# First layer norm regrouped into four-block batches shared by Vector, Scalar and GpSimd, and the weight loads moved to the sync queue

A Trainium2 kernel in raw Bass, reviewed for correctness before it was run.

## The reference

~~~python
import numpy as np
import jax
import jax.numpy as jnp
def _softmax(x, axis=-1):
    return jax.nn.softmax(x, axis=axis)
def _gelu(x):
    return jax.nn.gelu(x, approximate=True)
def _silu(x):
    return jax.nn.silu(x)
def _sigmoid(x):
    return jax.nn.sigmoid(x)
def _layernorm(x, axis=-1, eps=1e-05):
    m = jnp.mean(x, axis=axis, keepdims=True)
    v = jnp.var(x, axis=axis, keepdims=True)
    return (x - m) / jnp.sqrt(v + eps)
def _scatter_add(tgt, idx, src, axis=0):
    return tgt.at[idx].add(src)
def _segment_sum(src, seg, n):
    return jax.ops.segment_sum(src, seg, n)
kernel_name = 'mk_adj_preln_d2_adj_r2_453fcd'
def setup_inputs(seed: int=0):
    np.random.seed(seed)
    _w = jnp.asarray
    def _rec_inputs():
        import jax
        import jax.numpy as jnp
        _gk = jax.random.key(seed)
        x = -0.000929 + 1 * jax.random.normal(jax.random.fold_in(_gk, 1), (8192, 64), jnp.float32)
        _a = jax.random.bernoulli(jax.random.fold_in(_gk, 2), 0.000488281, (8192, 8192))
        _a = jnp.logical_or(_a, jnp.eye(8192, dtype=bool))
        _af = _a.astype(jnp.float32)
        _af = _af * jax.random.uniform(jax.random.fold_in(_gk, 3), (8192, 8192), jnp.float32, 0.05, 1)
        adj = _af
        return (x, adj)
    x, adj = _rec_inputs()
    def _L0_gnn_setup():
        import jax, jax.numpy as jnp
        import numpy as np
        N = 8192
        IN_C = 64
        OUT_C = 64
        key = jax.random.key(seed)
        k1, k2, k3 = jax.random.split(key, 3)
        x = jax.random.normal(k1, (N, IN_C), dtype=jnp.float32)
        adj = jax.random.uniform(k2, (N, N), dtype=jnp.float32)
        scale = jnp.sqrt(6.0 / (IN_C + OUT_C))
        weight = jax.random.uniform(k3, (IN_C, OUT_C), dtype=jnp.float32, minval=-scale, maxval=scale)
        return {'x': x, 'adj': adj, 'weight': weight}
    _L0_gnn_all = _L0_gnn_setup()
    _L0_gnn_in = {k: v for k, v in _L0_gnn_all.items() if k in ('weight',)}
    del _L0_gnn_all
    def _L1_gnn_setup():
        import jax, jax.numpy as jnp
        import numpy as np
        N, D = (6144, 64)
        def _ggc(x, adj, W, wih, whh, bih, bhh):
            m = adj @ (x @ W)
            gi = m @ wih.T + bih
            gh = x @ whh.T + bhh
            i_r, i_z, i_n = jnp.split(gi, 3, axis=-1)
            h_r, h_z, h_n = jnp.split(gh, 3, axis=-1)
            r = jax.nn.sigmoid(i_r + h_r)
            z = jax.nn.sigmoid(i_z + h_z)
            n = jnp.tanh(i_n + r * h_n)
            return (1.0 - z) * n + z * x
        key = jax.random.key(seed)
        ks = jax.random.split(key, 8)
        s = 1.0 / np.sqrt(D)
        return {'x': jax.random.normal(ks[0], (N, D), jnp.float32), 'adj': jax.random.uniform(ks[1], (N, N), jnp.float32), 'W1': jax.random.normal(ks[2], (D, D), jnp.float32) * s, 'wih1': jax.random.normal(ks[3], (3 * D, D), jnp.float32) * s, 'whh1': jax.random.normal(ks[4], (3 * D, D), jnp.float32) * s, 'bih1': jnp.zeros((3 * D,), jnp.float32), 'bhh1': jnp.zeros((3 * D,), jnp.float32), 'W2': jax.random.normal(ks[5], (D, D), jnp.float32) * s, 'wih2': jax.random.normal(ks[6], (3 * D, D), jnp.float32) * s, 'whh2': jax.random.normal(ks[7], (3 * D, D), jnp.float32) * s, 'bih2': jnp.zeros((3 * D,), jnp.float32), 'bhh2': jnp.zeros((3 * D,), jnp.float32)}
    _L1_gnn_all = _L1_gnn_setup()
    _L1_gnn_in = {k: v for k, v in _L1_gnn_all.items() if k in ('W1', 'wih1', 'whh1', 'bih1', 'bhh1', 'W2', 'wih2', 'whh2', 'bih2', 'bhh2')}
    del _L1_gnn_all
    return {'x': x, 'adj': adj, 'L0_gnn_weight': _L0_gnn_in['weight'], 'L1_gnn_W1': _L1_gnn_in['W1'], 'L1_gnn_wih1': _L1_gnn_in['wih1'], 'L1_gnn_whh1': _L1_gnn_in['whh1'], 'L1_gnn_bih1': _L1_gnn_in['bih1'], 'L1_gnn_bhh1': _L1_gnn_in['bhh1'], 'L1_gnn_W2': _L1_gnn_in['W2'], 'L1_gnn_wih2': _L1_gnn_in['wih2'], 'L1_gnn_whh2': _L1_gnn_in['whh2'], 'L1_gnn_bih2': _L1_gnn_in['bih2'], 'L1_gnn_bhh2': _L1_gnn_in['bhh2']}
def reference(x, adj, L0_gnn_weight, L1_gnn_W1, L1_gnn_wih1, L1_gnn_whh1, L1_gnn_bih1, L1_gnn_bhh1, L1_gnn_W2, L1_gnn_wih2, L1_gnn_whh2, L1_gnn_bih2, L1_gnn_bhh2):
    import jax
    import jax.numpy as jnp
    def _L0_gnn_ref(x, adj, weight):
        import jax, jax.numpy as jnp
        import numpy as np
        N = 8192
        IN_C = 64
        OUT_C = 64
        agg = adj @ x
        return agg @ weight
    def _L1_gnn_ref(x, adj, W1, wih1, whh1, bih1, bhh1, W2, wih2, whh2, bih2, bhh2):
        import jax, jax.numpy as jnp
        import numpy as np
        N, D = (6144, 64)
        def _ggc(x, adj, W, wih, whh, bih, bhh):
            m = adj @ (x @ W)
            gi = m @ wih.T + bih
            gh = x @ whh.T + bhh
            i_r, i_z, i_n = jnp.split(gi, 3, axis=-1)
            h_r, h_z, h_n = jnp.split(gh, 3, axis=-1)
            r = jax.nn.sigmoid(i_r + h_r)
            z = jax.nn.sigmoid(i_z + h_z)
            n = jnp.tanh(i_n + r * h_n)
            return (1.0 - z) * n + z * x
        h = jax.nn.relu(_ggc(x, adj, W1, wih1, whh1, bih1, bhh1))
        return jax.nn.relu(_ggc(h, adj, W2, wih2, whh2, bih2, bhh2))
    h = jnp.maximum(_layernorm(x, axis=-1), 0.0)
    x = x + _L0_gnn_ref(h, adj, L0_gnn_weight)
    h = jnp.maximum(_layernorm(x, axis=-1), 0.0)
    x = x + _L1_gnn_ref(h, adj, L1_gnn_W1, L1_gnn_wih1, L1_gnn_whh1, L1_gnn_bih1, L1_gnn_bhh1, L1_gnn_W2, L1_gnn_wih2, L1_gnn_whh2, L1_gnn_bih2, L1_gnn_bhh2)
    return x
_drawn_inputs = setup_inputs
def setup_inputs(seed=0):
    import zlib
    import numpy as np
    out = dict(_drawn_inputs(seed))
    spreads = {'L1_gnn_bih1': (0.0, 0.613),
     'L1_gnn_bhh1': (0.0, 0.8),
     'L1_gnn_bih2': (0.0, 0.509),
     'L1_gnn_bhh2': (0.0, 0.748)}
    factors = {}
    for name, (base, spread) in spreads.items():
        noise = np.random.default_rng([zlib.crc32(name.encode()), seed]).standard_normal(out[name].shape)
        drawn = base * np.exp(spread * noise) if base else spread * noise
        out[name] = jnp.asarray(drawn.astype(out[name].dtype))
    for name, factor in factors.items():
        out[name] = (out[name] * factor).astype(out[name].dtype)
    return out
~~~

## The kernel before

This version passed the check below.

~~~python
import numpy as np
import concourse.bass as bass
from concourse import mybir
from concourse.alu_op_type import AluOpType as ALU
from contextlib import ExitStack
N, C = 8192, 64
P = 128
B = 512
NB = N // B
KT = B // P
QUAD = 4
NQ = NB // QUAD
RAW = 4
UNITS = 2
UW = KT * B // UNITS
SPL = 4
EPS = 1e-5
G = 4 * C
def build(nc, blocks, x, w0, w1, w2, wi1, wi2, wh1, wh2, ident_in, out):
    f32, f32r = mybir.dt.float32, mybir.dt.float32r
    ACT = mybir.ActivationFunctionType
    AX = mybir.AxisListType
    ctx = ExitStack()
    with ctx:
        def sb(name, shape, dt=f32):
            return ctx.enter_context(nc.sbuf_tensor(name, shape, dt))
        def pb(name, shape):
            return ctx.enter_context(nc.psum_tensor(name, shape, f32))
        def sem(name):
            return ctx.enter_context(nc.semaphore(name))
        ya = sb("ya", [P, NB, KT, 2 * C], f32r)
        yb = sb("yb", [P, NB, KT, 2 * C], f32r)
        part = sb("part", [P, NB, B])
        x1 = sb("x1", [P, NB, KT, C])
        hall = sb("hall", [P, NB, KT, C])
        raw = sb("raw", [P, RAW, UNITS, UW])
        hi = sb("hi", [P, SPL, UW], f32r)
        lo = sb("lo", [P, SPL, UW], f32r)
        w0s = sb("w0s", [P, C])
        w1s = sb("w1s", [C, C])
        w2s = sb("w2s", [C, C])
        wi = [sb("wi1s", [P, 3 * C]), sb("wi2s", [P, 3 * C])]
        wh = [sb("wh1s", [C + 2, G]), sb("wh2s", [C + 2, G])]
        ident = sb("ident", [P, P])
        mt = sb("mt", [P, B])
        ht = sb("ht", [C + 2, B])
        hs = sb("hs", [P, KT, C])
        dev = sb("dev", [P, KT, C])
        sq = sb("sq", [P, KT, C])
        st = sb("st", [P, 5, KT])
        rz = sb("rz", [P, KT, 2 * C])
        acc_a = pb("acc_a", [P, 2, B])
        acc_b = pb("acc_b", [P, 2, B])
        ps_g = pb("ps_g", [P, KT, G])
        ps_t = ps_g[:, :B // G, :].rearrange("p a b -> p (a b)")
        acc_c = pb("acc_c", [P, B])
        ps_y = pb("ps_y", [P, KT, P])
        loaded = [sem(f"loaded{s}") for s in range(RAW)]
        hi_ready = sem("hi_ready")
        lo_ready = sem("lo_ready")
        used = sem("used")
        consts_in = sem("consts_in")
        x_in = [sem("x_in_right"), sem("x_in_rest")]
        zeroed = sem("zeroed")
        ones_set = sem("ones_set")
        ln_step = sem("ln_step")
        var_ready = sem("var_ready")
        std_ready = sem("std_ready")
        h_ready = sem("h_ready")
        y1_hi = sem("y1_hi")
        y1_ready = sem("y1_ready")
        e1_mt = sem("e1_mt")
        e1_part = sem("e1_part")
        e1_agg = sem("e1_agg")
        e1_x1 = sem("e1_x1")
        e1_t = sem("e1_t")
        e1_ht = sem("e1_ht")
        e1_kept = sem("e1_kept")
        e1_y = sem("e1_y")
        e1_yhi = sem("e1_yhi")
        y2_ready = sem("y2_ready")
        g_old = sem("g_old")
        g_oldt = sem("g_oldt")
        g_oldht = sem("g_oldht")
        g_mt = sem("g_mt")
        g_part = sem("g_part")
        g_gates = sem("g_gates")
        g_rz = sem("g_rz")
        g_step = sem("g_step")
        g_narg = sem("g_narg")
        g_n = sem("g_n")
        g_h = sem("g_h")
        g_t = sem("g_t")
        g_ht = sem("g_ht")
        g_kept = sem("g_kept")
        g_y = sem("g_y")
        g_yhi = sem("g_yhi")
        y3_ready = sem("y3_ready")
        below_part = sem("below_part")
        stored = sem("stored")
        past_sp, past_dve, past_pool, past_pe = (sem(f"past_{e}") for e in ("sp", "dve", "pool", "pe"))
        block = ctx.enter_context(nc.Block())
        OTHERS = {1: [(2, 8)], 0: [(1, 12), (1, 8)]}
        def quads_of(sweep, s):
            if sweep == 1:
                two = [(q, 0) for q in range(s)]
                return two[:-1] + [(q, 0) for q in range(NQ - 1, s - 1, -1)] + two[-1:]
            if sweep == 2:
                two = [(q, 0) for q in range(NQ - 1, s, -1)]
                one, order = [(s, 0)] + OTHERS.get(s, []), []
                while len(one) > 1:
                    order, one = order + [one.pop(0), two.pop(0)], one
                return order + one + two
            return [(q, 0) for q in range(s, -1, -1)
                    if not any(q == q2 and s * QUAD <= QUAD * s2 + below < (s + 1) * QUAD
                               for s2 in OTHERS for q2, below in OTHERS[s2])]
        T2 = NB * NB
        T3 = T2 + sum(QUAD * QUAD * len(quads_of(2, s)) for s in range(NQ))
        T_END = T3 + sum(QUAD * QUAD * len(quads_of(3, s)) for s in range(NQ))
        def runs(sweep):
            t0 = {1: 0, 2: T2, 3: T3}[sweep]
            found = []
            for s in (range(NQ) if sweep == 1 else range(NQ - 1, -1, -1)):
                quads = quads_of(sweep, s)
                first, step = (QUAD * s, 1) if sweep == 1 else (QUAD * s + QUAD - 1, -1)
                cuts = [(first, QUAD)]
                if (sweep == 1 and s == 0) or (sweep > 1 and s == NQ - 1):
                    cuts = [(first, 1), (first + step, QUAD - 1)]
                if sweep == 2 and s == NQ - 1:
                    cuts = [(first, 1), (first - 1, 1), (first - 2, QUAD - 2)]
                if sweep == 2 and s == NQ - 2:
                    cuts = [(first, 1), (first - 1, QUAD - 1)]
                for a, n in cuts:
                    late = sweep == 2 and NB - QUAD - 1 <= a <= NB - 3
                    found.append((s, a, step, n, quads, t0, late))
                    t0 += n * len(quads) * QUAD
            return found
        def ks(q):
            return range(QUAD * q + QUAD - 1, QUAD * q - 1, -1)
        E1_TURNS = {"take": 2, "project": 1, "norm": 4, "root": 5, "h": 6, "turn": 5, "turned": 8, "y": 7, "y_halves": 10}
        def gru_turns(blocks_of_row):
            if blocks_of_row == QUAD:
                return {"old": 0, "take": 2, "sums": 1, "sigmoid": 3, "tanh": 4, "turn": 3, "turned": 5, "y": 4, "y_halves": 6}
            if blocks_of_row == 2 * QUAD:
                return {"old": 0, "take": 2, "sums": 1, "sigmoid": 4, "tanh": 5, "turn": 4, "turned": 6, "y": 5, "y_halves": 7}
            return {"old": 0, "take": 2, "sums": 1, "sigmoid": 4, "tanh": 5, "turn": 5, "turned": 7, "y": 6, "y_halves": 9}
        BELOW = QUAD * sum(len(x) for x in OTHERS.values())
        def below_before(s, o, quads, i):
            done = QUAD * sum(len(x) for s2, x in OTHERS.items() if s2 > s)
            return done + (o - QUAD * (NQ - 1 - s)) * len(OTHERS[s]) + sum(1 for _, below in quads[:i] if below)
        def over_rows(eng, sweep, body):
            for s, a, step, n, quads, t0, late in runs(sweep):
                o = a if sweep == 1 else NB - 1 - a
                if n == 1:
                    body(s, a, o, quads, t0, o == 0, late)
                else:
                    with eng.Fori(0, n) as r:
                        body(s, a + step * r, o + r, quads, t0 + r * (QUAD * len(quads)), False, late)
        @block.sync
        def _(sp):
            def load(row, k, t, m):
                sp.wait_ge(lo_ready, UNITS * (t + m + 1))
                sp.sem_inc(past_sp, 1)
                sp.dma_start(raw[:, m % RAW, :, :].rearrange("p u w -> p (u w)"), blocks[row, k, :, :]).then_inc(loaded[m % RAW], 16)
            for sweep in (1, 2, 3):
                def row_loads(s, row, o, quads, t, first, late):
                    m = 0
                    for q, below in quads:
                        for k in ks(q):
                            load(row + below, QUAD * q + m if first and sweep == 2 else k, t, m)
                            m += 1
                over_rows(sp, sweep, row_loads)
            sp.wait_ge(stored, 16 * NB)
        @block.scalar
        def _(act):
            act.dma_start(x1[:, NB - QUAD:, :, :], x[:, NB - QUAD:, :, :]).then_inc(x_in[0], 16)
            act.dma_start(x1[:, :NB - QUAD, :, :], x[:, :NB - QUAD, :, :]).then_inc(x_in[1], 16)
            for dst, src in ((w0s[:C, :], w0), (w0s[C:, :], w0), (w1s[:, :], w1), (w2s[:, :], w2),
                             (wi[0][:C, :], wi1), (wi[0][C:, :], wi1), (wi[1][:C, :], wi2), (wi[1][C:, :], wi2),
                             (wh[0][:, :], wh1), (wh[1][:, :], wh2), (ident[:, :], ident_in)):
                act.dma_start(dst, src).then_inc(consts_in, 16)
            def split(t, m):
                act.wait_ge(loaded[m % RAW], (t + m - m % RAW) * (16 // RAW) + 16)
                for u in range(UNITS):
                    slot = (UNITS * m + u) % SPL
                    act.wait_ge(used, UNITS * (t + m) + u + 1)
                    nc.scalar.copy(hi[:, slot, :], raw[:, m % RAW, u, :]).then_inc(hi_ready, 1)
            def root(e):
                act.wait_ge(var_ready, e + 1)
                nc.scalar.activation(st[:, 3, :], st[:, 2, :], ACT.Sqrt).then_inc(std_ready, 1)
            def transposed(src_sem, n, dst_sem):
                act.wait_ge(src_sem, n)
                nc.scalar.copy(ht[:C, :], ps_t[:C, :]).then_inc(dst_sem, 1)
            def row1(s, row, o, quads, t, first, late):
                m = 0
                for q, _ in quads:
                    for k in ks(q):
                        if first:
                            if m:
                                y1_hi_half(m - 1, NB - m)
                            split(t, m)
                            root(m)
                        else:
                            if m == E1_TURNS["take"]:
                                e1_part_save(o - 1, row - 1, t)
                            if m == E1_TURNS["root"]:
                                root(NB + o - 1)
                            if m == E1_TURNS["turned"]:
                                transposed(e1_t, o, e1_ht)
                            if m == E1_TURNS["y_halves"]:
                                e1_y_hi(o - 1, row - 1)
                            split(t, m)
                        m += 1
                if first:
                    y1_hi_half(NB - 1, 0)
            def y1_hi_half(m, k):
                act.wait_ge(h_ready, m + 1)
                nc.scalar.copy(ya[:, k, :, :C], hs[:, :, :]).then_inc(y1_hi, 1)
            def e1_part_save(e, prev, t):
                act.wait_ge(used, UNITS * t + SPL)
                nc.scalar.copy(part[:, prev, :], acc_b[:, prev % 2, :]).then_inc(e1_part, 1)
            def e1_y_hi(e, prev):
                act.wait_ge(e1_y, e + 1)
                nc.scalar.copy(yb[:, prev, :, :C], ps_y[:, :, :C]).then_inc(e1_yhi, 1)
            act.wait_ge(zeroed, 1)
            over_rows(act, 1, row1)
            def g_sig(e):
                act.wait_ge(g_gates, e + 1)
                nc.scalar.activation(rz[:, :, :], ps_g[:, :, :2 * C], ACT.Sigmoid).then_inc(g_rz, 1)
            def g_tanh(e):
                act.wait_ge(g_narg, e + 1)
                nc.scalar.activation(sq[:, :, :], sq[:, :, :], ACT.Tanh).then_inc(g_n, 1)
            def g_part_save(e, prev, t):
                act.wait_ge(g_mt, e + 1)
                nc.scalar.copy(part[:, prev, :], acc_a[:, prev % 2, :]).then_inc(g_part, 1)
            def g_y_hi(e, prev):
                act.wait_ge(g_y, e + 1)
                nc.scalar.copy(ya[:, prev, :, :C], ps_y[:, :, :C]).then_inc(g_yhi, 1)
            def gru_rows(sweep):
                def row(s, row_, o, quads, t, first, late):
                    ends = 2 if first else sweep
                    prev, e = (0, NB - 1) if first else (row_ + 1, o - 1 + NB * (sweep - 2))
                    turn = gru_turns(QUAD * len(quads))
                    for m in range(QUAD * len(quads) + 1):
                        if first and sweep == 2:
                            if m == 2:
                                e1_part_save(NB - 1, NB - 1, T2)
                                root(2 * NB - 1)
                                transposed(e1_t, NB, e1_ht)
                            if m == 3:
                                e1_y_hi(NB - 1, NB - 1)
                            if m == 4:
                                act.wait_ge(zeroed, 2)
                        else:
                            if late and m + QUAD == gru_turns(QUAD)["turned"]:
                                transposed(g_t, e, g_ht)
                            if late and m + QUAD == gru_turns(QUAD)["y_halves"]:
                                g_y_hi(e - 1, prev + 1)
                            if m == turn["take"]:
                                transposed(g_oldt, e + 1, g_oldht)
                                if ends == 2:
                                    g_part_save(e, prev, t)
                            if m == turn["sigmoid"]:
                                g_sig(e)
                            if m == turn["tanh"]:
                                g_tanh(e)
                            if ends == 2 and m == turn["turned"]:
                                transposed(g_t, e + 1, g_ht)
                            if ends == 2 and m == turn["y_halves"]:
                                g_y_hi(e, prev)
                        if m < QUAD * len(quads):
                            split(t, m)
                return row
            over_rows(act, 2, gru_rows(2))
            over_rows(act, 3, gru_rows(3))
            transposed(g_oldt, 2 * NB, g_oldht)
            g_sig(2 * NB - 1)
            g_tanh(2 * NB - 1)
        @block.vector
        def _(dve):
            dve.sem_inc(below_part, 1)
            dve.sem_inc(lo_ready, UNITS * RAW)
            nc.vector.memset(acc_b[:, :, :], 0.0).then_inc(zeroed, 1)
            nc.vector.memset(ht[C:, :], 1.0).then_inc(ones_set, 1)
            def split(t, m):
                for u in range(UNITS):
                    slot = (UNITS * m + u) % SPL
                    dve.wait_ge(hi_ready, UNITS * (t + m) + u + 1)
                    nc.vector.tensor_tensor(lo[:, slot, :], raw[:, m % RAW, u, :], hi[:, slot, :].bitcast(f32),
                                            ALU.subtract).then_inc(lo_ready, 1)
            LN_STEPS = 6
            def ln_first(e, row):
                def step(i, ins):
                    ins.then_inc(ln_step, 1)
                    dve.wait_ge(ln_step, e * LN_STEPS + i)
                step(1, nc.vector.tensor_reduce(st[:, 0, :], x1[:, row, :, :], AX.X, ALU.add))
                step(2, nc.vector.tensor_scalar(st[:, 1, :], st[:, 0, :], -1.0 / C, None, ALU.mult))
                step(3, nc.vector.tensor_tensor(dev[:, :, :], x1[:, row, :, :],
                                                st[:, 1, :].unsqueeze(2).to_broadcast([P, KT, C]), ALU.add))
                step(4, nc.vector.tensor_tensor(sq[:, :, :], dev[:, :, :], dev[:, :, :], ALU.mult))
                step(5, nc.vector.tensor_reduce(st[:, 0, :], sq[:, :, :], AX.X, ALU.add))
                nc.vector.tensor_scalar(st[:, 2, :], st[:, 0, :], 1.0 / C, EPS, ALU.mult, ALU.add).then_inc(var_ready, 1)
            def ln_second(e):
                dve.wait_ge(std_ready, e + 1)
                nc.vector.reciprocal(st[:, 4, :], st[:, 3, :]).then_inc(ln_step, 1)
                dve.wait_ge(ln_step, e * LN_STEPS + 6)
                nc.vector.scalar_tensor_tensor(out=hs[:, :, :], in0=dev[:, :, :], scalar=0.0,
                                               in1=st[:, 4, :].unsqueeze(2).to_broadcast([P, KT, C]),
                                               op0=ALU.max, op1=ALU.mult).then_inc(h_ready, 1)
            def e1_take(e, prev, t):
                dve.wait_ge(used, UNITS * t + SPL)
                nc.vector.tensor_copy(mt[:, :], acc_a[:, prev % 2, :]).then_inc(e1_mt, 1)
            def e1_norm(e, prev):
                dve.wait_ge(e1_agg, e + 1)
                nc.vector.tensor_tensor(x1[:, prev, :, :], x1[:, prev, :, :], ps_y[:, :, :C], ALU.add)\
                    .then_inc(e1_x1, 1)
                dve.wait_ge(e1_x1, e + 1)
                dve.sem_inc(past_dve, 1)
                ln_first(NB + e, prev)
            def e1_y_lo(e, prev):
                dve.wait_ge(e1_kept, e + 1)
                dve.wait_ge(e1_yhi, e + 1)
                nc.vector.tensor_tensor(yb[:, prev, :, C:], ps_y[:, :, :C], yb[:, prev, :, :C].bitcast(f32),
                                        ALU.subtract).then_inc(y2_ready, 1)
            def row1(s, row, o, quads, t, first, late):
                m = 0
                for q, _ in quads:
                    for k in ks(q):
                        if first:
                            if m == QUAD:
                                dve.wait_ge(x_in[1], 16)
                            ln_first(m, k)
                            split(t, m)
                            if m:
                                dve.wait_ge(y1_ready, m)
                            ln_second(m)
                            if m == NB - 1:
                                dve.wait_ge(y1_ready, NB)
                        else:
                            if m == E1_TURNS["take"]:
                                e1_take(o - 1, row - 1, t)
                            if m == E1_TURNS["norm"]:
                                e1_norm(o - 1, row - 1)
                            if m == E1_TURNS["h"]:
                                ln_second(NB + o - 1)
                            if m == E1_TURNS["y_halves"]:
                                e1_y_lo(o - 1, row - 1)
                            split(t, m)
                        m += 1
            dve.wait_ge(x_in[0], 16)
            over_rows(dve, 1, row1)
            G_STEPS = 5
            def g_do(e, i, ins):
                ins.then_inc(g_step, 1)
                dve.wait_ge(g_step, e * G_STEPS + i)
            def g_take(e, prev, t, acc):
                dve.wait_ge(used, UNITS * t + SPL)
                nc.vector.tensor_tensor(mt[:, :], acc, part[:, prev, :], ALU.add).then_inc(g_mt, 1)
            def g_argument(e):
                dve.wait_ge(g_rz, e + 1)
                g_do(e, 1, nc.vector.tensor_tensor(sq[:, :, :], rz[:, :, :C], ps_g[:, :, 3 * C:], ALU.mult))
                nc.vector.tensor_tensor(sq[:, :, :], sq[:, :, :], ps_g[:, :, 2 * C:3 * C], ALU.add).then_inc(g_narg, 1)
            def g_state(e, prev, last):
                def step(i, ins):
                    g_do(e, i, ins)
                dve.wait_ge(g_n, e + 1)
                step(2, nc.vector.tensor_tensor(dev[:, :, :], hs[:, :, :], sq[:, :, :], ALU.subtract))
                step(3, nc.vector.tensor_tensor(dev[:, :, :], dev[:, :, :], rz[:, :, C:], ALU.mult))
                step(4, nc.vector.tensor_tensor(dev[:, :, :], dev[:, :, :], sq[:, :, :], ALU.add))
                if last:
                    step(5, nc.vector.scalar_tensor_tensor(out=hs[:, :, :], in0=dev[:, :, :], scalar=0.0,
                                                           in1=x1[:, prev, :, :], op0=ALU.max, op1=ALU.add))
                    dve.sem_inc(g_h, 1)
                else:
                    step(5, nc.vector.tensor_scalar(hs[:, :, :], dev[:, :, :], 0.0, None, ALU.max))
                    dve.sem_inc(g_h, 1)
            def take_below(n, row, t_done):
                dve.wait_ge(g_part, NB - QUAD * 2)
                dve.wait_ge(below_part, n + 1)
                dve.wait_ge(used, UNITS * t_done + SPL)
                nc.vector.tensor_tensor(part[:, row, :], acc_c[:, :], part[:, row, :], ALU.add).then_inc(below_part, 1)
            def g_y_lo(e, prev):
                dve.wait_ge(g_yhi, e + 1)
                nc.vector.tensor_tensor(ya[:, prev, :, C:], ps_y[:, :, :C], ya[:, prev, :, :C].bitcast(f32),
                                        ALU.subtract).then_inc(y3_ready, 1)
            def gru_rows(sweep):
                def row(s, row_, o, quads, t, first, late):
                    ends = 2 if first else sweep
                    prev, e = (0, NB - 1) if first else (row_ + 1, o - 1 + NB * (sweep - 2))
                    turn = gru_turns(QUAD * len(quads))
                    for m in range(QUAD * len(quads) + 1):
                        if first and sweep == 2:
                            if m == 2:
                                e1_take(NB - 1, NB - 1, T2)
                                e1_norm(NB - 1, NB - 1)
                                ln_second(2 * NB - 1)
                            if m == 3:
                                e1_y_lo(NB - 1, NB - 1)
                                nc.vector.memset(acc_a[:, :, :], 0.0).then_inc(zeroed, 1)
                        else:
                            if late and m + QUAD == gru_turns(QUAD)["y_halves"]:
                                g_y_lo(e - 1, prev + 1)
                            if m == turn["take"]:
                                g_take(e, prev, t, acc_b[:, (prev + 1) % 2, :] if ends == 2 else acc_a[:, prev % 2, :])
                            if m == turn["sigmoid"]:
                                g_argument(e)
                            if m == turn["tanh"]:
                                g_state(e, prev, ends == 3)
                            if ends == 2 and m == turn["y_halves"]:
                                g_y_lo(e, prev)
                        i = (m - 2) // QUAD - 1
                        if m % QUAD == 2 and i > 0 and quads[i][1]:
                            take_below(below_before(s, o, quads, i), row_ + quads[i][1], t + m - 2)
                        if m < QUAD * len(quads):
                            split(t, m)
                return row
            over_rows(dve, 2, gru_rows(2))
            dve.wait_ge(below_part, 1 + BELOW)
            over_rows(dve, 3, gru_rows(3))
            g_take(2 * NB - 1, 0, T_END, acc_a[:, 0, :])
            g_argument(2 * NB - 1)
            g_state(2 * NB - 1, 0, True)
        @block.gpsimd
        def _(pool):
            with pool.Fori(0, NB) as m:
                pool.wait_ge(y1_hi, m + 1)
                pool.sem_inc(past_pool, 1)
                nc.gpsimd.tensor_tensor(ya[:, NB - 1 - m, :, C:], hs[:, :, :],
                                        ya[:, NB - 1 - m, :, :C].bitcast(f32), ALU.subtract).then_inc(y1_ready, 1)
            with pool.Fori(0, NB) as e:
                pool.wait_ge(h_ready, NB + e + 1)
                pool.sem_inc(past_pool, 1)
                nc.gpsimd.tensor_copy(hall[:, e, :, :], hs[:, :, :]).then_inc(e1_kept, 1)
            def fetch(e, row):
                nc.gpsimd.tensor_copy(hs[:, :, :], hall[:, row, :, :]).then_inc(g_old, 1)
            pool.wait_ge(e1_kept, NB)
            pool.wait_ge(e1_t, NB)
            fetch(0, NB - 1)
            with pool.Fori(0, NB - 1) as e:
                pool.wait_ge(g_h, e + 1)
                pool.sem_inc(past_pool, 1)
                nc.gpsimd.tensor_copy(hall[:, NB - 1 - e, :, :], hs[:, :, :]).then_inc(g_kept, 1)
                pool.wait_ge(g_kept, e + 1)
                pool.sem_inc(past_pool, 1)
                pool.wait_ge(g_t, e + 1)
                pool.sem_inc(past_pool, 1)
                fetch(e + 1, NB - 2 - e)
            pool.wait_ge(g_h, NB)
            nc.gpsimd.tensor_copy(hall[:, 0, :, :], hs[:, :, :]).then_inc(g_kept, 1)
            pool.wait_ge(g_kept, NB)
            pool.wait_ge(g_t, NB)
            fetch(NB, NB - 1)
            with pool.Fori(0, NB - 1) as e:
                pool.wait_ge(g_h, NB + e + 1)
                pool.sem_inc(past_pool, 1)
                pool.dma_start(out[NB - 1 - e, :, :], hs[:, :, :]).then_inc(stored, 16)
                pool.wait_ge(stored, 16 * (e + 1))
                pool.sem_inc(past_pool, 1)
                fetch(NB + e + 1, NB - 2 - e)
            pool.wait_ge(g_h, 2 * NB)
            pool.dma_start(out[0, :, :], hs[:, :, :]).then_inc(stored, 16)
        @block.tensor
        def _(pe):
            pe.sem_inc(used, SPL)
            pe.wait_ge(consts_in, 16 * 11)
            def product(t, m, parts):
                for u in range(UNITS):
                    slot = (UNITS * m + u) % SPL
                    pe.wait_ge(lo_ready, UNITS * (t + m + RAW) + u + 1)
                    for i in range(KT // UNITS):
                        kt = KT // UNITS * u + i
                        for y, k, acc, opens, closes in parts:
                            for half in (hi, lo):
                                last = nc.tensor.matmul(acc, y[:, k, kt, :], half[:, slot, i * B:(i + 1) * B],
                                                        start=opens and kt == 0 and half is hi,
                                                        stop=closes and kt == KT - 1 and half is lo)
                    last.then_inc(used, 1)
            def transpose_state(sem_done):
                for i in range(KT):
                    last = nc.tensor.transpose(ps_t[:C, i * P:(i + 1) * P], hs[:, i, :], ident[:, :])
                last.then_inc(sem_done, 1)
            def times(dst, lhs, rows, w, sem_done):
                for i in range(KT):
                    last = nc.tensor.matmul(dst[:, i, :C], lhs[:rows, i * P:(i + 1) * P], w[:rows, :],
                                            start=True, stop=True)
                last.then_inc(sem_done, 1)
            def e1_project(e):
                pe.wait_ge(e1_mt, e + 1)
                times(ps_y, mt, P, w0s, e1_agg)
            def e1_transpose(e):
                pe.wait_ge(h_ready, NB + e + 1)
                pe.sem_inc(past_pe, 1)
                transpose_state(e1_t)
            def e1_next(e):
                pe.wait_ge(e1_ht, e + 1)
                times(ps_y, ht, C, w1s, e1_y)
            def row1(s, row, o, quads, t, first, late):
                if s:
                    pe.wait_ge(e1_part, o - 1)
                m = 0
                for q, _ in quads:
                    for k in ks(q):
                        parts = [(ya, k, acc_a[:, row % 2, :], m == 0, m == NB - 1)]
                        if first:
                            pe.wait_ge(y1_ready, m + 1)
                        if q < s:
                            if m == NB - QUAD:
                                pe.wait_ge(y2_ready, QUAD * s)
                            parts.append((yb, k, acc_b[:, row % 2, :], m == QUAD * [x < s for x, _ in quads].index(True), m == NB - 1))
                        product(t, m, parts)
                        if not first:
                            if m == E1_TURNS["project"]:
                                e1_project(o - 1)
                            if m == E1_TURNS["turn"]:
                                e1_transpose(o - 1)
                            if m == E1_TURNS["y"]:
                                e1_next(o - 1)
                        m += 1
            over_rows(pe, 1, row1)
            def g_old_transpose(e):
                pe.wait_ge(g_old, e + 1)
                pe.sem_inc(past_pe, 1)
                transpose_state(g_oldt)
            def g_sums(e, layer):
                pe.wait_ge(g_mt, e + 1)
                pe.wait_ge(g_oldht, e + 1)
                for i in range(KT):
                    nc.tensor.matmul(ps_g[:, i, :], ht[:, i * P:(i + 1) * P], wh[layer][:, :], start=True, stop=False)
                    last = nc.tensor.matmul(ps_g[:, i, :3 * C], mt[:, i * P:(i + 1) * P], wi[layer][:, :],
                                            start=False, stop=True)
                last.then_inc(g_gates, 1)
            def g_transpose(e):
                pe.wait_ge(g_h, e + 1)
                pe.sem_inc(past_pe, 1)
                transpose_state(g_t)
            def g_next(e):
                pe.wait_ge(g_ht, e + 1)
                times(ps_y, ht, C, w2s, g_y)
            def gru_rows(sweep):
                def row(s, row_, o, quads, t, first, late):
                    ends = 2 if first else sweep
                    e = NB - 1 if first else o - 1 + NB * (sweep - 2)
                    turn = gru_turns(QUAD * len(quads))
                    if sweep == 2 and first:
                        pe.wait_ge(e1_part, NB - 1)
                    if sweep == 2 and len(quads) > 1:
                        pe.wait_ge(g_part, e)
                    if sweep == 3 and s == NQ - 1:
                        pe.wait_ge(g_part, NB - 1 if first else NB)
                    m = 0
                    for i, (q, below) in enumerate(quads):
                        for k in ks(q):
                            if first and sweep == 2:
                                if m == 3:
                                    pe.wait_ge(y2_ready, NB)
                                k = QUAD * q + m
                            if sweep == 2 and k == QUAD * (s + 1):
                                pe.wait_ge(y3_ready, NB - k)
                            if below:
                                if m % QUAD == 0:
                                    pe.wait_ge(below_part, below_before(s, o, quads, i) + 1)
                                parts = [(ya, k, acc_c[:, :], m % QUAD == 0, m % QUAD == QUAD - 1)]
                            elif sweep == 2:
                                parts = [(yb, k, acc_b[:, (row_ + 1) % 2, :], m == 0, m == QUAD * len(quads) - 1)]
                                if q > s:
                                    opens = QUAD * [x > s and not y for x, y in quads].index(True)
                                    parts.append((ya, k, acc_a[:, row_ % 2, :], m == opens, k == QUAD * (s + 1)))
                            else:
                                if first and k == 0:
                                    pe.wait_ge(y3_ready, NB)
                                parts = [(ya, k, acc_a[:, row_ % 2, :], m == 0, k == 0)]
                            product(t, m, parts)
                            if first and sweep == 2:
                                if m == 0:
                                    e1_project(NB - 1)
                                if m == 1:
                                    e1_transpose(NB - 1)
                                    e1_next(NB - 1)
                                if m == 3:
                                    pe.wait_ge(zeroed, 2)
                                    pe.wait_ge(e1_part, NB)
                            else:
                                if late and m + QUAD == gru_turns(QUAD)["y"]:
                                    g_next(e - 1)
                                if m == turn["old"]:
                                    g_old_transpose(e)
                                if m == turn["sums"]:
                                    g_sums(e, ends - 2)
                                if m == turn["turn"] and ends == 2:
                                    g_transpose(e)
                                if m == turn["y"] and ends == 2:
                                    g_next(e)
                            m += 1
                return row
            over_rows(pe, 2, gru_rows(2))
            over_rows(pe, 3, gru_rows(3))
            g_old_transpose(2 * NB - 1)
            g_sums(2 * NB - 1, 1)
def kernel(x, adj, L0_gnn_weight, L1_gnn_W1, L1_gnn_wih1, L1_gnn_whh1, L1_gnn_bih1, L1_gnn_bhh1,
           L1_gnn_W2, L1_gnn_wih2, L1_gnn_whh2, L1_gnn_bih2, L1_gnn_bhh2):
    import concourse.bacc as bacc
    from concourse.bass_utils import run_bass_kernel_spmd
    def lay(a):
        return np.ascontiguousarray(np.asarray(a))
    def hidden(whh, bih, bhh):
        a = np.zeros((C + 2, G), np.float32)
        whh_t = np.asarray(whh).T
        a[:C, :2 * C] = whh_t[:, :2 * C]
        a[:C, 3 * C:] = whh_t[:, 2 * C:]
        a[C, :3 * C] = np.asarray(bih)
        a[C + 1, :2 * C] = np.asarray(bhh)[:2 * C]
        a[C + 1, 3 * C:] = np.asarray(bhh)[2 * C:]
        return a
    blocks = lay(np.asarray(adj).reshape(NB, B, NB, KT, P).transpose(0, 2, 4, 3, 1)).reshape(NB, NB, P, KT * B)
    arrays = {
        "blocks": blocks,
        "x": lay(np.asarray(x).reshape(NB, KT, P, C).transpose(2, 0, 1, 3)),
        "w0": lay(L0_gnn_weight), "w1": lay(L1_gnn_W1), "w2": lay(L1_gnn_W2),
        "wi1": lay(np.asarray(L1_gnn_wih1).T), "wi2": lay(np.asarray(L1_gnn_wih2).T),
        "wh1": hidden(L1_gnn_whh1, L1_gnn_bih1, L1_gnn_bhh1),
        "wh2": hidden(L1_gnn_whh2, L1_gnn_bih2, L1_gnn_bhh2),
        "ident": np.eye(P, dtype=np.float32),
    }
    nc = bacc.Bacc("TRN2", target_bir_lowering=False, num_devices=1)
    args = [nc.dram_tensor(f"in_{n}", a.shape, mybir.dt.from_np(a.dtype), kind="ExternalInput").ap()
            for n, a in arrays.items()]
    out = nc.dram_tensor("out_x", (NB, P, KT * C), mybir.dt.float32, kind="ExternalOutput").ap()
    build(nc, *args, out)
    r = run_bass_kernel_spmd(nc, [{f"in_{n}": a for n, a in arrays.items()}], core_ids=[0])
    got = r.results[0]["out_x"]
    return got.reshape(NB, P, KT, C).transpose(0, 2, 1, 3).reshape(N, C)
~~~

## The change

The first layer norm ran once per 512-row block inside the first adjacency row. It now runs once per quad of four blocks, with Vector taking sums and scaling, Scalar squaring and taking roots, and GpSimd subtracting means and forming the low halves. Buffers idle at that point (`part`, `rz`, `hall`) hold the intermediates, so later quads are prepared while earlier ones are multiplied. The weight loads move behind the first four adjacency loads, and the Tensor engine waits for them only after its first row.

~~~diff
--- before.py
+++ after.py
@@ -54,16 +54,31 @@
         ps_g = pb("ps_g", [P, KT, G])
         ps_t = ps_g[:, :B // G, :].rearrange("p a b -> p (a b)")
         acc_c = pb("acc_c", [P, B])
         ps_y = pb("ps_y", [P, KT, P])
+        QT = QUAD * KT
+        def rows_of(buf, b):
+            q = NQ - 1 - b
+            return buf[:, QUAD * q:QUAD * (q + 1), :, :].rearrange("p a k c -> p (a k) c")
+        def scratch(b, i):
+            first = QUAD * (NQ - 1 - b) + i * QUAD // 2
+            return part[:, first:first + QUAD // 2, :].rearrange("p a (k c) -> p (a k) c", c=C)
+        def stat(b, i):
+            return rz[:, b, i * QT:(i + 1) * QT]
+        def spread(per_row):
+            return per_row.unsqueeze(2).to_broadcast([P, QT, C])
         loaded = [sem(f"loaded{s}") for s in range(RAW)]
         hi_ready = sem("hi_ready")
         lo_ready = sem("lo_ready")
         used = sem("used")
         consts_in = sem("consts_in")
         x_in = [sem("x_in_right"), sem("x_in_rest")]
         zeroed = sem("zeroed")
         ones_set = sem("ones_set")
+        y1_mean = sem("y1_mean")
+        y1_dev = sem("y1_dev")
+        y1_sq = sem("y1_sq")
+        y1_step = sem("y1_step")
         ln_step = sem("ln_step")
         var_ready = sem("var_ready")
         std_ready = sem("std_ready")
         h_ready = sem("h_ready")
@@ -136,8 +151,9 @@
                     t0 += n * len(quads) * QUAD
             return found
         def ks(q):
             return range(QUAD * q + QUAD - 1, QUAD * q - 1, -1)
+        Y1_TURNS = {"mean": -5, "square": -3, "var": -2, "root": -1, "h": -1, "hi": 0}
         E1_TURNS = {"take": 2, "project": 1, "norm": 4, "root": 5, "h": 6, "turn": 5, "turned": 8, "y": 7, "y_halves": 10}
         def gru_turns(blocks_of_row):
             if blocks_of_row == QUAD:
                 return {"old": 0, "take": 2, "sums": 1, "sigmoid": 3, "tanh": 4, "turn": 3, "turned": 5, "y": 4, "y_halves": 6}
@@ -165,8 +181,14 @@
             for sweep in (1, 2, 3):
                 def row_loads(s, row, o, quads, t, first, late):
                     m = 0
                     for q, below in quads:
+                        if first and sweep == 1 and m == RAW:
+                            for dst, src in ((w0s[:C, :], w0), (w0s[C:, :], w0), (w1s[:, :], w1), (w2s[:, :], w2),
+                                             (wi[0][:C, :], wi1), (wi[0][C:, :], wi1), (wi[1][:C, :], wi2),
+                                             (wi[1][C:, :], wi2), (wh[0][:, :], wh1), (wh[1][:, :], wh2),
+                                             (ident[:, :], ident_in)):
+                                sp.dma_start(dst, src).then_inc(consts_in, 16)
                         for k in ks(q):
                             load(row + below, QUAD * q + m if first and sweep == 2 else k, t, m)
                             m += 1
                 over_rows(sp, sweep, row_loads)
@@ -174,12 +196,8 @@
         @block.scalar
         def _(act):
             act.dma_start(x1[:, NB - QUAD:, :, :], x[:, NB - QUAD:, :, :]).then_inc(x_in[0], 16)
             act.dma_start(x1[:, :NB - QUAD, :, :], x[:, :NB - QUAD, :, :]).then_inc(x_in[1], 16)
-            for dst, src in ((w0s[:C, :], w0), (w0s[C:, :], w0), (w1s[:, :], w1), (w2s[:, :], w2),
-                             (wi[0][:C, :], wi1), (wi[0][C:, :], wi1), (wi[1][:C, :], wi2), (wi[1][C:, :], wi2),
-                             (wh[0][:, :], wh1), (wh[1][:, :], wh2), (ident[:, :], ident_in)):
-                act.dma_start(dst, src).then_inc(consts_in, 16)
             def split(t, m):
                 act.wait_ge(loaded[m % RAW], (t + m - m % RAW) * (16 // RAW) + 16)
                 for u in range(UNITS):
                     slot = (UNITS * m + u) % SPL
@@ -195,34 +213,45 @@
                 m = 0
                 for q, _ in quads:
                     for k in ks(q):
                         if first:
-                            if m:
-                                y1_hi_half(m - 1, NB - m)
+                            for b in range(1, NQ):
+                                if m == QUAD * b + Y1_TURNS["square"]:
+                                    y1_square(b)
+                                if m == QUAD * b + Y1_TURNS["root"]:
+                                    y1_root(b)
+                                if m == QUAD * b + Y1_TURNS["hi"]:
+                                    y1_hi_half(b)
                             split(t, m)
-                            root(m)
                         else:
                             if m == E1_TURNS["take"]:
                                 e1_part_save(o - 1, row - 1, t)
                             if m == E1_TURNS["root"]:
-                                root(NB + o - 1)
+                                root(NQ + o - 1)
                             if m == E1_TURNS["turned"]:
                                 transposed(e1_t, o, e1_ht)
                             if m == E1_TURNS["y_halves"]:
                                 e1_y_hi(o - 1, row - 1)
                             split(t, m)
                         m += 1
-                if first:
-                    y1_hi_half(NB - 1, 0)
-            def y1_hi_half(m, k):
-                act.wait_ge(h_ready, m + 1)
-                nc.scalar.copy(ya[:, k, :, :C], hs[:, :, :]).then_inc(y1_hi, 1)
+            def y1_square(b):
+                act.wait_ge(y1_dev, b + 1)
+                nc.scalar.activation(scratch(b, 1), scratch(b, 0), ACT.Square).then_inc(y1_sq, 1)
+            def y1_root(b):
+                act.wait_ge(var_ready, b + 1)
+                nc.scalar.activation(stat(b, 3), stat(b, 2), ACT.Sqrt).then_inc(std_ready, 1)
+            def y1_hi_half(b):
+                act.wait_ge(h_ready, b + 1)
+                nc.scalar.copy(rows_of(ya, b)[:, :, :C], rows_of(hall, b)).then_inc(y1_hi, 1)
             def e1_part_save(e, prev, t):
                 act.wait_ge(used, UNITS * t + SPL)
                 nc.scalar.copy(part[:, prev, :], acc_b[:, prev % 2, :]).then_inc(e1_part, 1)
             def e1_y_hi(e, prev):
                 act.wait_ge(e1_y, e + 1)
                 nc.scalar.copy(yb[:, prev, :, :C], ps_y[:, :, :C]).then_inc(e1_yhi, 1)
+            y1_square(0)
+            y1_root(0)
+            y1_hi_half(0)
             act.wait_ge(zeroed, 1)
             over_rows(act, 1, row1)
             def g_sig(e):
                 act.wait_ge(g_gates, e + 1)
@@ -244,9 +273,9 @@
                     for m in range(QUAD * len(quads) + 1):
                         if first and sweep == 2:
                             if m == 2:
                                 e1_part_save(NB - 1, NB - 1, T2)
-                                root(2 * NB - 1)
+                                root(NQ + NB - 1)
                                 transposed(e1_t, NB, e1_ht)
                             if m == 3:
                                 e1_y_hi(NB - 1, NB - 1)
                             if m == 4:
@@ -302,9 +331,9 @@
                 nc.vector.tensor_scalar(st[:, 2, :], st[:, 0, :], 1.0 / C, EPS, ALU.mult, ALU.add).then_inc(var_ready, 1)
             def ln_second(e):
                 dve.wait_ge(std_ready, e + 1)
                 nc.vector.reciprocal(st[:, 4, :], st[:, 3, :]).then_inc(ln_step, 1)
-                dve.wait_ge(ln_step, e * LN_STEPS + 6)
+                dve.wait_ge(ln_step, (e - NQ) * LN_STEPS + 6)
                 nc.vector.scalar_tensor_tensor(out=hs[:, :, :], in0=dev[:, :, :], scalar=0.0,
                                                in1=st[:, 4, :].unsqueeze(2).to_broadcast([P, KT, C]),
                                                op0=ALU.max, op1=ALU.mult).then_inc(h_ready, 1)
             def e1_take(e, prev, t):
@@ -315,9 +344,9 @@
                 nc.vector.tensor_tensor(x1[:, prev, :, :], x1[:, prev, :, :], ps_y[:, :, :C], ALU.add)\
                     .then_inc(e1_x1, 1)
                 dve.wait_ge(e1_x1, e + 1)
                 dve.sem_inc(past_dve, 1)
-                ln_first(NB + e, prev)
+                ln_first(e, prev)
             def e1_y_lo(e, prev):
                 dve.wait_ge(e1_kept, e + 1)
                 dve.wait_ge(e1_yhi, e + 1)
                 nc.vector.tensor_tensor(yb[:, prev, :, C:], ps_y[:, :, :C], yb[:, prev, :, :C].bitcast(f32),
@@ -326,29 +355,51 @@
                 m = 0
                 for q, _ in quads:
                     for k in ks(q):
                         if first:
-                            if m == QUAD:
-                                dve.wait_ge(x_in[1], 16)
-                            ln_first(m, k)
+                            for b in range(1, NQ):
+                                if m == max(0, QUAD * b + Y1_TURNS["mean"]):
+                                    if b == 1:
+                                        dve.wait_ge(x_in[1], 16)
+                                    y1_means(b)
+                                if m == QUAD * b + Y1_TURNS["var"]:
+                                    y1_var(b)
+                                if m == QUAD * b + Y1_TURNS["h"]:
+                                    y1_h(b)
                             split(t, m)
-                            if m:
-                                dve.wait_ge(y1_ready, m)
-                            ln_second(m)
-                            if m == NB - 1:
-                                dve.wait_ge(y1_ready, NB)
                         else:
                             if m == E1_TURNS["take"]:
                                 e1_take(o - 1, row - 1, t)
                             if m == E1_TURNS["norm"]:
                                 e1_norm(o - 1, row - 1)
                             if m == E1_TURNS["h"]:
-                                ln_second(NB + o - 1)
+                                ln_second(NQ + o - 1)
                             if m == E1_TURNS["y_halves"]:
                                 e1_y_lo(o - 1, row - 1)
                             split(t, m)
                         m += 1
+            Y1_STEPS = 3
+            def y1_do(b, i, ins):
+                ins.then_inc(y1_step, 1)
+                dve.wait_ge(y1_step, b * Y1_STEPS + i)
+            def y1_means(b):
+                y1_do(b, 1, nc.vector.tensor_reduce(stat(b, 0), rows_of(x1, b), AX.X, ALU.add))
+                nc.vector.tensor_scalar(stat(b, 1), stat(b, 0), -1.0 / C, None, ALU.mult).then_inc(y1_mean, 1)
+            def y1_var(b):
+                dve.wait_ge(y1_sq, b + 1)
+                y1_do(b, 2, nc.vector.tensor_reduce(stat(b, 0), scratch(b, 1), AX.X, ALU.add))
+                nc.vector.tensor_scalar(stat(b, 2), stat(b, 0), 1.0 / C, EPS, ALU.mult, ALU.add).then_inc(var_ready, 1)
+            def y1_h(b):
+                dve.wait_ge(std_ready, b + 1)
+                y1_do(b, 3, nc.vector.reciprocal(stat(b, 4), stat(b, 3)))
+                nc.vector.scalar_tensor_tensor(out=rows_of(hall, b), in0=scratch(b, 0), scalar=0.0,
+                                               in1=spread(stat(b, 4)), op0=ALU.max, op1=ALU.mult).then_inc(h_ready, 1)
             dve.wait_ge(x_in[0], 16)
+            y1_means(0)
+            dve.wait_ge(y1_mean, 1)
+            nc.vector.tensor_tensor(scratch(0, 0), rows_of(x1, 0), spread(stat(0, 1)), ALU.add).then_inc(y1_dev, 1)
+            y1_var(0)
+            y1_h(0)
             over_rows(dve, 1, row1)
             G_STEPS = 5
             def g_do(e, i, ins):
                 ins.then_inc(g_step, 1)
@@ -392,9 +443,9 @@
                         if first and sweep == 2:
                             if m == 2:
                                 e1_take(NB - 1, NB - 1, T2)
                                 e1_norm(NB - 1, NB - 1)
-                                ln_second(2 * NB - 1)
+                                ln_second(NQ + NB - 1)
                             if m == 3:
                                 e1_y_lo(NB - 1, NB - 1)
                                 nc.vector.memset(acc_a[:, :, :], 0.0).then_inc(zeroed, 1)
                         else:
@@ -421,15 +472,22 @@
             g_argument(2 * NB - 1)
             g_state(2 * NB - 1, 0, True)
         @block.gpsimd
         def _(pool):
-            with pool.Fori(0, NB) as m:
-                pool.wait_ge(y1_hi, m + 1)
-                pool.sem_inc(past_pool, 1)
-                nc.gpsimd.tensor_tensor(ya[:, NB - 1 - m, :, C:], hs[:, :, :],
-                                        ya[:, NB - 1 - m, :, :C].bitcast(f32), ALU.subtract).then_inc(y1_ready, 1)
+            for b in range(NQ):
+                if b + 1 < NQ:
+                    pool.wait_ge(y1_mean, b + 2)
+                    if b == 0:
+                        pool.wait_ge(y1_dev, 1)
+                    nc.gpsimd.tensor_tensor(scratch(b + 1, 0), rows_of(x1, b + 1), spread(stat(b + 1, 1)),
+                                            ALU.add).then_inc(y1_dev, 1)
+                pool.wait_ge(y1_hi, b + 1)
+                for k in ks(NQ - 1 - b):
+                    nc.gpsimd.tensor_tensor(ya[:, k, :, C:], hall[:, k, :, :],
+                                            ya[:, k, :, :C].bitcast(f32), ALU.subtract).then_inc(y1_ready, 1)
+            pool.wait_ge(y1_ready, NB)
             with pool.Fori(0, NB) as e:
-                pool.wait_ge(h_ready, NB + e + 1)
+                pool.wait_ge(h_ready, NQ + e + 1)
                 pool.sem_inc(past_pool, 1)
                 nc.gpsimd.tensor_copy(hall[:, e, :, :], hs[:, :, :]).then_inc(e1_kept, 1)
             def fetch(e, row):
                 nc.gpsimd.tensor_copy(hs[:, :, :], hall[:, row, :, :]).then_inc(g_old, 1)
@@ -461,9 +519,8 @@
             pool.dma_start(out[0, :, :], hs[:, :, :]).then_inc(stored, 16)
         @block.tensor
         def _(pe):
             pe.sem_inc(used, SPL)
-            pe.wait_ge(consts_in, 16 * 11)
             def product(t, m, parts):
                 for u in range(UNITS):
                     slot = (UNITS * m + u) % SPL
                     pe.wait_ge(lo_ready, UNITS * (t + m + RAW) + u + 1)
@@ -487,9 +544,9 @@
             def e1_project(e):
                 pe.wait_ge(e1_mt, e + 1)
                 times(ps_y, mt, P, w0s, e1_agg)
             def e1_transpose(e):
-                pe.wait_ge(h_ready, NB + e + 1)
+                pe.wait_ge(h_ready, NQ + e + 1)
                 pe.sem_inc(past_pe, 1)
                 transpose_state(e1_t)
             def e1_next(e):
                 pe.wait_ge(e1_ht, e + 1)
@@ -507,8 +564,10 @@
                             if m == NB - QUAD:
                                 pe.wait_ge(y2_ready, QUAD * s)
                             parts.append((yb, k, acc_b[:, row % 2, :], m == QUAD * [x < s for x, _ in quads].index(True), m == NB - 1))
                         product(t, m, parts)
+                        if first and m == NB - 1:
+                            pe.wait_ge(consts_in, 16 * 11)
                         if not first:
                             if m == E1_TURNS["project"]:
                                 e1_project(o - 1)
                             if m == E1_TURNS["turn"]:
~~~

## The check

The check is the build for the chip, then a run in the instruction-level simulator with its race detector on. The run must end, and the outputs must be finite and agree with the reference within bounds. The ways it can end:

A. it passes
B. a data race: two accesses to the same memory (SBUF, PSUM or DRAM) that nothing orders, a PSUM bank conflict among them
C. a semaphore race: a wait that different increments can meet, or an increment or clear that is not ordered with a wait and can change what the wait sees
D. deadlock or hang: instructions wait on each other for ever, whether the build finds the cycle, the simulator stops, or the run times out
E. NaN or inf turns up in an output or on the way
F. wrong values: finite, but they differ from the reference by more than the check allows
G. a read of memory that was never written or still holds another tile's data, or an access out of bounds
H. the build refuses the kernel: no space, an operand or instruction that the hardware rules do not allow, or a check of the builder such as low-precision accumulation
I. the chip stops the program with an error

## The review, before the run

**Shapes and views.** `rows_of` merges four blocks into [128, 16, 64], or [128, 16, 128] for `ya`. `scratch(b, i)` is two rows of `part`: 2 x 512 = 16 x 64, starting at row 4(3-b)+2i, so the eight scratch areas tile `part` without overlap. `stat(b, i)` ends at column 80 of 128, and b is at most 3 with `KT` = 4. All strides merge. The Square, broadcast add and f32r subtract use forms like those already in the kernel. No buffer is added.

**Order of own-step waits.** On Vector, means fall at m = 0, 3, 7, var at 2, 6, 10, and h at 3, 7, 11. At m = 3 and m = 7 the loop over b emits h(b) before means(b+1). The `y1_step` increments therefore run 1..12 in the order `b * Y1_STEPS + i` expects.

**Renumbered counters.** `var_ready`, `std_ready` and `h_ready` now get 4 early increments and then 16. Every later use carries the offset: `root(NQ + o - 1)`, `ln_second(NQ + o - 1)`, both drain calls with `NQ + NB - 1`, and `h_ready, NQ + e + 1` on Pool and PE. `ln_step` restarts at zero, matching `ln_first(e, prev)` and `(e - NQ) * LN_STEPS + 6`.

**Two producers of one semaphore.** `y1_dev` is raised by Vector for b = 0 and by Pool for b = 1..3. Pool first executes `pool.wait_ge(y1_dev, 1)`, so its increments cannot stand in for Vector's. The other new semaphores have one producing engine each.

**Deadlock, the least trusted place.** Four engines interleave here.
- Pool needs `y1_mean` >= 2 before the first low halves. Vector gives it at m = 0, after `x_in[1]` and without waiting for Pool.
- Pool needs `y1_mean` >= 3 next. Vector reaches means(2) after h(1), which needs root(1) at Scalar m = 3. That follows Scalar split(2), which needs `used` >= 6, so product 0 only. Product 0 needs low half 15, already issued.
- For `y1_mean` >= 4, root(2) follows split(6), so products through 4. Product 4 needs `y1_ready` >= 5, from Pool's b = 1 group, which precedes that wait.
- hi(3) at m = 12 needs h(3), then root(3) after split(10), so product 8, from Pool's b = 2 group.

Every dependency points backwards, so there is no cycle.

**Data order for reused memory.**
- `scratch(b, 0)`: writer to Scalar by `y1_dev`, then Vector by `y1_sq`. Scalar's first `part` save in row 1 follows its own wait on `h_ready` >= 4, so Vector has finished reading.
- `stat(b, 0)` is rewritten in `y1_var` only after `y1_sq`. For b = 1..3 that chain includes Pool's wait on `y1_mean`, and for b = 0 Vector's own wait on it, so the mean's read is complete.
- `x1`: Pool's last read reaches Vector through `y1_sq` >= 4 before `e1_norm` updates any row. Its DMA is ordered to Pool through Vector's `x_in[1]` wait and `y1_mean`.
- `hall`: Vector writes, Scalar reads after `h_ready`, Pool after `y1_hi`. Pool overwrites only after `pool.wait_ge(y1_ready, NB)`.
- `ya`: PE waits `y1_ready` >= m + 1. `ks(NQ - 1 - b)` gives k = 15..0, the order of the row's products.
- `rz` is next written by the sigmoid in sweep 2, long after its statistics are read.
- `hs` is unused in the first row, so Vector's removed `y1_ready` waits protected nothing that remains.

**Weights.** The second quad starts at m = 4 = `RAW`, so all 11 DMAs are issued once, and nothing later than load 3 gates them. PE waits for 16 * 11 after product 15; the first use is `e1_project` in row 1. Waiting for the total agrees with the Trainium skill's "DMA: Bandwidth & Descriptors" page: only the full count shows that the data has landed.

**PSUM.** The new vector, scalar and GpSimd work touches no PSUM. `zeroed` still precedes every Scalar read of `acc_b`.

**Numerics.** The formula is the same: mean, centred squares, eps, square root, reciprocal, max and multiply in fp32. The high and low halves are formed from the same fp32 value as before.

Chances: A 90%, B 3%, C 2%, D 2%, E 0.5%, F 1%, G 0.5%, H 0.8%, I 0.2%.

Forecast: A.

## The result

The version passed the check.

## Which parts matter

Each of these was run through the same check:

- the change without its part at lines 425 to 511 (from `with pool.Fori(0, NB) as m:`) of the kernel before: read memory that it had not written, or went out of bounds ("RuntimeError: Attempt to read data for sbuf tensor hs (id: 24) accessed memory that's uninitialized")

## Why

**Retired use of `hs`.** In the first row, h now goes to `hall` and nothing writes `hs`. The run without the part from `with pool.Fori(0, NB) as m:` shows this. There, `y1_hi` reaches 1 after the first batch, so the old loop gets through its wait and reads `hs`. The simulator stopped with an uninitialised read of `hs`. The new Pool code reads `hall[:, k, :, :]` after `pool.wait_ge(y1_hi, b + 1)`. Scalar raises that semaphore after `act.wait_ge(h_ready, b + 1)`, so Vector's write comes first.

**Renumbered counts.** `h_ready` gets 4 increments from the batches and 16 more for the blocks, so 20 in all. The Pool copy and the PE transpose wait for `NQ + e + 1`, at most 20. Kept on Pool alone, the old `NB + e + 1` would ask for 17 at e = 0. In Vector's order, `ln_second` raises `h_ready` to 5 before `e1_y_lo` waits on `e1_kept`, which that Pool copy raises. Vector would then wait for Pool, and Pool for an increment that stands later in Vector's code (not run).

`ln_step` starts at zero again. The first `ln_second(4)` waits for (4 - 4) * 6 + 6 = 6, which is five steps and the reciprocal. Without the subtraction it would wait for 30 (not run).

**The four-engine chain.** Batch 1 takes means on Vector at m = 0, the subtraction on Pool, the square on Scalar at m = 1, and var on Vector at m = 2. Root on Scalar and h on Vector follow at m = 3, and the high half on Scalar at m = 4. Scalar's `split(m)` waits for `used` up to 2m + 2, which products 0 to m - 2 satisfy, given the four initial counts.

A small move would break it. With "mean" at -2, `y1_means(1)` would stand at Vector's m = 2, after `split(1)`, which waits for `hi_ready` 3. Scalar's `y1_square(1)` stands at m = 1, before the `split(1)` that raises it. Scalar would wait for Pool's `y1_dev`, Pool for Vector's `y1_mean`, and Vector for Scalar: a deadlock (not run).

**Pool's order.** Pool subtracts batch b + 1 before forming the low halves of batch b. For b = 1 it needs `y1_mean` 3, raised at Vector's m = 3 after `h(1)`. That depends on no product after product 0, while these low halves are first needed by product 4.

**Borrowed memory.** `scratch` lies in `part`, `stat` in `rz`. The last reader of both is `y1_h(3)`, which raises `h_ready` to 4. Scalar waits for that at m = 12 of the first row, before any `e1_part_save` or sigmoid writes there. Pool's reads of `x1` and `stat(b, 1)` pass through `y1_dev`, Scalar's square and `y1_sq` back to Vector, before `y1_var` and before `e1_norm` change anything.

**Weights.** The eleven loads are issued at m = 4, before load 4 and its wait. PE waits for 16 * 11 after product 15, and the first use of a weight is in the next row. Only the total is awaited, so the order in which the loads finish does not matter.

**Not settled.** The part left out also holds the changed `h_ready` waits on Pool and PE and the moved weight wait. That run stopped at `hs`, so it tests none of them. The chains above are read from the code, supported only by the pass as a whole.

## On a chip

The pass does not show that `Square` and `Sqrt` on silicon give the simulator's values: the Trainium skill's "ScalarE: Activation LUTs" page describes both as table evaluations, with a loose budget for sqrt that it says to verify. No run shown measures the accuracy of the new `ACT.Square` step on a chip, or whether the regrouping saves time there.

## The review in hindsight

The forecast was right. The deciding step was the one headed "Deadlock, the least trusted place": it turned the cross-engine waits it listed into product numbers and found that each of them points backwards. The note that "`hs` is unused in the first row" agrees with the run without the Pool and PE part, where the old reader found `hs` unwritten.

One guard the review names is right but not the only one. The review says Pool's increments of `y1_dev` cannot stand in for Vector's because of `pool.wait_ge(y1_dev, 1)`. Pool has already waited for `y1_mean` 2, which Vector raises after `y1_var(0)`. That waited for `y1_sq` 1, so Scalar had already passed its `y1_dev` wait for batch 0. The order therefore holds without the quoted line, which is a second guard. Whether the check would accept the kernel without it was not run.

## What to carry to other kernels

When a stage is moved to a different buffer, find every reader of the old one: here the old Pool loop, left in place, read `hs`, which nothing had yet written. When a stage is batched, recount each semaphore shared with later stages and check every later wait against the new total. Where several engines prepare data for a loop that also feeds them, write each wait as the loop trip it depends on and check that it points backwards.
